# A change to a kernel

A Trainium2 kernel in raw Bass. Each change is traced through the code before it is run; then its result is given, and at the end why.

## The inputs

From the reference program:

~~~python
kernel_name = 'mk_xattn_ffn_d1_seqx_r8_da9ce2'
~~~

The reference program's inputs, by name, type and shape:

~~~text
x: float32 [16, 64, 128]
ctx_1024: float32 [16, 64, 128]
L0_xattn_igate_kernel: float32 [384, 8]
L0_xattn_igate_bias: float32 [8]
L0_xattn_fgate_kernel: float32 [384, 8]
L0_xattn_fgate_bias: float32 [8]
L0_xattn_outnorm_weight: float32 [8, 16]
L0_ffn_g1: float32 [128]
L0_ffn_be1: float32 [128]
L0_ffn_mix_w: float32 [128, 128]
L0_ffn_mix_b: float32 [128]
L0_ffn_g2: float32 [128]
L0_ffn_be2: float32 [128]
L0_ffn_router_w: float32 [128, 8]
L0_ffn_w1: float32 [8, 128, 512]
L0_ffn_b1: float32 [8, 512]
L0_ffn_w2: float32 [8, 512, 128]
L0_ffn_b2: float32 [8, 128]
~~~

## The kernel

This version passes the check below. Parts that the changes do not touch are left out, as marked.

~~~python
from contextlib import ExitStack
import concourse.bass as bass
from concourse import mybir
ALU = mybir.AluOpType
ACT = mybir.ActivationFunctionType
AX = mybir.AxisListType
F32 = mybir.dt.float32
F32R = mybir.dt.float32r
BF16 = mybir.dt.bfloat16
B, S, E, NH = 16, 64, 128, 8
DH = E // NH
NT = B * S // 128
NX, F = 8, 512
FC = F // 128
TOK = B * S
RS_WRITTEN = [0, 1, 2, 4, 5, 7, 8, 9]
W0, W1, W2, W3, W4, W5, W6, W7 = 11, 23, 3, 0, 2, 4, 1, 4
B1_AT, G1_AT, G2_AT, B2_AT, NVEC = 0, NX * FC, NX * FC + 2, NX * FC + 4, NX * FC + 4 + NX
NEG = -1.0e30
LOWEST = -3.0e38
UW = DH + 2
EARLY, LAST = 2, NX * FC - 1
T_BANK, Z_BANK = (4, 3), (5, 2)
ORDER = [jp * (NT // 2) + jh for jh in range(NT // 2) for jp in range(2)]
class Steps:
    def __init__(self, engine, sem):
        self.engine, self.sem, self.n = engine, sem, 0
    def mark(self, instruction):
        instruction.then_inc(self.sem, 1)
        self.n += 1
    def wait(self):
        self.engine.wait_ge(self.sem, self.n)
    def then(self, instruction):
        self.mark(instruction)
        self.wait()
def build(nc, x, ctx_in, ig_k, ig_b, fg_k, fg_b, onorm_w, g1, be1, mix_w, mix_b, g2, be2,
          router_w, w1, b1, w2, b2, out):
    stack = ExitStack()
    with stack:
        def sb(name, shape, dt=F32):
            return stack.enter_context(nc.sbuf_tensor(name, shape, dt))
        def sem(name):
            return stack.enter_context(nc.semaphore(name))
        ident = sb("ident", [128, 128])
        ident_r = sb("ident_r", [128, 128], F32R)
        ident_bf = sb("ident_bf", [128, 128], BF16)
        eye2 = sb("eye2", [128, S])
# ... lines 48 to 55 left out
        zeros = sb("zeros", [128, S])
# ... lines 57 to 63 left out
        k_m = comb_all[:, 4:6].rearrange("p a (j g b t) -> p (a j) g b t", g=2, b=2, t=S)
# ... lines 65 to 71 left out
        vecs = sb("vecs", [NVEC, 128])
        vecs_t = sb("vecs_t", [128, NVEC])
# ... lines 74 to 89 left out
        a_blk = sb("a_blk", [128, 2, NT * NH])
        c_blk = sb("c_blk", [128, 2, NT * NH])
        top_a = sb("top_a", [128, S])
        top_hi = sb("top_hi", [128, S], F32R)
        top_lo = sb("top_lo", [128, S], F32R)
        m_full = sb("m_full", [128, S])
# ... lines 96 to 99 left out
        cmat = sb("cmat", [128, 2, NH, S])
# ... lines 101 to 150 left out
        comb_dram = nc.dram_tensor("comb_dram", (NX, TOK), F32, kind="Internal").ap()
        ps = stack.enter_context(nc.psum_tensor("ps", [128, 8, 512], F32))
        names = (
# ... lines 154 to 158 left out
            "a_k a_q a_v2 a_exp a_ln a_cblk a_em a_dec a_usq a_rs a_nrow a_zn a_nt a_n2 a_rexp a_combt a_h a_hi a_vecs a_id "
            "a_ct t_ctx t_q t_gates t_cs t_at t_ct t_em t_vecs t_l t_qk t_pv t_nrow t_z t_n2 t_router t_combt "
            "t_up t_down t_acc t_fin"
        ).split()
        s = {n: sem(n) for n in names}
        ld_raw = [s["ld_raw0"], s["ld_raw1"]]
        def u_half(half):
            v = ps[:, 4 + 2 * half:6 + 2 * half, 0:2 * NH * UW]
            return v.rearrange("p j (c d) -> p j c d", d=UW)
        blk = (stack.enter_context(nc.Block()))
        xv = x.rearrange("(j b) s (g e) -> b s j g e", b=2, g=2)
        cv = ctx_in.rearrange("(j b) s (g e) -> b s j g e", b=2, g=2)
        x1v = x1.rearrange("p j (g e) -> p j g e", g=2)
        cxv = cx.rearrange("p j (g e) -> p j g e", g=2)
        x2v = x.rearrange("(jp t) s e -> jp s t e", jp=2)
        outv = out.rearrange("(jp t) s e -> jp s t e", jp=2)
        def load_raw(eng, e, slot):
            if isinstance(e, int):
                a, b = w1[e], w2[e]
            else:
                a, b = w1[bass.ds(e, 1), :, :].squeeze(0), w2[bass.ds(e, 1), :, :].squeeze(0)
            eng.dma_start(raw[:, slot, 0:F], a).then_inc(ld_raw[slot], 16)
            eng.dma_start(raw[:, slot, F:2 * F].rearrange("p (c d) -> p c d", c=FC),
                          b.rearrange("(c p) d -> p c d", p=128)).then_inc(ld_raw[slot], 16)
        def q_diag(engine, n, done, own_wait=False):
            j = ORDER[n]
            engine.wait_ge(s["a_q"], j // 4 + 1)
            engine.wait_ge(s["c_small"], 3)
            if n >= 4:
                engine.wait_ge(s["t_qk"], n - 3)
            for rh in range(2):
                rows = slice(64 * rh, 64 * rh + 64)
                for g in range(2):
                    engine.tensor_tensor(qd[rows, n % 4, g], q_t[rows, j, rh ^ g, None, :].to_broadcast([64, 4, S]),
                                         e4[rows, :, None].to_broadcast([64, 4, S]), ALU.mult).then_inc(done, 1)
                if own_wait:
                    engine.wait_ge(done, 4 * (n // 2) + 2 * (rh + 1))
        @blk.sync
        def _(sp):
            sp.dma_start(x1v[0:64], xv[0]).then_inc(s["ld_x"], 16)
            for g in range(2):
                sp.dma_start(x1v[64:128, :, 1 - g], xv[1, :, :, g]).then_inc(s["ld_x"], 16)
            sp.dma_start(cxv[0:64], cv[0]).then_inc(s["ld_ctx"], 16)
            for g in range(2):
                sp.dma_start(cxv[64:128, :, 1 - g], cv[1, :, :, g]).then_inc(s["ld_ctx"], 16)
            for half in range(2):
                for n, kern in ((0, fg_k), (1, ig_k)):
                    sp.dma_start(wg[64 * half:64 * half + 64, :, :, 8 * n:8 * n + 8],
                                 kern.rearrange("(c g r) h -> r c g h", c=3, g=2)).then_inc(s["ld_gate"], 16)
            for n, bias in ((0, fg_b), (1, ig_b)):
                sp.dma_start(gbias[:, 8 * n:8 * n + 8],
                             bias.rearrange("(a h) -> a h", a=1).to_broadcast([128, NH])).then_inc(s["ld_gate"], 16)
            for jp in range(2):
                sp.dma_start(x2[64 * jp:64 * jp + 64], x2v[jp]).then_inc(s["ld_x2"], 16)
            load_raw(sp, 0, 0)
            sp.dma_start(vecs[B1_AT:G1_AT, :], b1.rearrange("e (c f) -> (e c) f", f=128)).then_inc(s["ld_vecs"], 16)
            for n, v in enumerate((g1, be1, g2, be2)):
                sp.dma_start(vecs[G1_AT + n:G1_AT + n + 1, :], v.rearrange("(a n) -> a n", a=1)).then_inc(s["ld_vecs"], 16)
            sp.dma_start(vecs[B2_AT:NVEC, :], b2).then_inc(s["ld_vecs"], 16)
            sp.dma_start(onw[:], onorm_w.rearrange("h d -> (h d)").rearrange("(a n) -> a n", a=1)
                         .to_broadcast([128, E])).then_inc(s["ld_onw"], 16)
            sp.dma_start(mixw[:], mix_w).then_inc(s["ld_mix"], 16)
            sp.dma_start(mixb[:], mix_b.rearrange("(a n) -> a n", a=1)).then_inc(s["ld_mix"], 16)
            sp.dma_start(rw[:], router_w).then_inc(s["ld_rw"], 16)
            load_raw(sp, 1, 1)
            def load_next(e, slot):
                sp.wait_ge(s["v_whi"], e - 1)
                sp.wait_ge(s["p_wlo"], e - 1)
                load_raw(sp, e, slot)
            load_next(2, 0)
            load_next(3, 1)
            sp.wait_ge(s["a_combt"], 2)
            sp.dma_start(comb_dram, comb_t[:]).then_inc(s["comb_out"], 16)
            sp.wait_ge(s["comb_out"], 16)
            for done, e0, n in ((s["comb_first"], 0, 2), (s["comb_rest"], 2, NX - 2)):
                sp.dma_start(comb_all[:, e0:e0 + n, :],
                             comb_dram[e0:e0 + n, :].rearrange("(a e) t -> a e t", a=1)
                             .to_broadcast([128, n, TOK])).then_inc(done, 16)
            with sp.Fori(2, NX // 2) as i:
                for slot in range(2):
                    load_next(2 * i + slot, slot)
            for half in range(2):
                h4 = slice(4 * half, 4 * half + 4)
                sp.wait_ge(s["v_fin"], half + 1)
                for jp in range(2):
                    sp.dma_start(outv[jp, :, h4], fin[64 * jp:64 * jp + 64, h4]).then_inc(s["out_done"], 16)
            sp.wait_ge(s["out_done"], 64)
        @blk.gpsimd
        def _(pool):
# ... lines 248 to 255 left out
            pool.wait_ge(s["c_ident"], 1)
            pool.tensor_tensor(eye2[:], ident[:, 0:S], ident[:, S:128], ALU.add).then_inc(s["c_small"], 1)
            k.then(pool.affine_select(out=tri[:], in_=tri[:], compare_op=ALU.is_ge, fill=0.0, base=0,
                                      pattern=[[1, 128]], channel_multiplier=-1))
# ... lines 260 to 265 left out
            k.then(pool.tensor_scalar(e8[:], e8[:], DH ** -0.5, None, ALU.mult))
            pool.tensor_tensor(e4[:], e8[:, 0:4], e8[:, 4:8], ALU.add).then_inc(s["c_small"], 1)
            pool.affine_select(out=head_of_row[:], in_=head_of_row[:], compare_op=ALU.is_equal, fill=0.0, base=0,
                               pattern=[[-1, NH], [-NH, 16]], channel_multiplier=1).then_inc(s["c_masks"], 1)
# ... lines 270 to 284 left out
                pool.wait_ge(s["c_v2zero"], b + 2)
            def weigh_heads(half):
                pool.wait_ge(s["v_uc"], half + 1)
                pool.tensor_tensor(ucw[:, 4 * half:4 * half + 4], uc[:, half].rearrange("p (t e) -> p t e", e=E),
                                   onw[:, None, :].to_broadcast([128, 4, E]), ALU.mult).then_inc(s["p_ucw"], 1)
            def first_norm(half):
                pool.wait_ge(s["v_mr1"], half + 1)
                for i in range(4):
                    pool.tensor_scalar(y0[:, 4 * half + i], x_mid[:, 4 * half + i], r1[:, half, 0, i:i + 1],
                                       mr1[:, half, 0, i:i + 1], ALU.mult, ALU.add).then_inc(s["p_y0"], 1)
            def w_low(e, slot):
                pool.wait_ge(s["v_whi"], e + 1)
                pool.tensor_tensor(w_lo[:, slot, :], raw[:, slot, :], w_hi[:, slot, :].bitcast(F32), ALU.subtract
                                   ).then_inc(s["p_wlo"], 1)
            q_diag(pool, 1, s["p_qd"], own_wait=True)
            q_diag(pool, 3, s["p_qd"], own_wait=True)
            q_diag(pool, 5, s["p_qd"], own_wait=True)
            w_low(0, 0)
            q_diag(pool, 7, s["p_qd"], own_wait=True)
            pool.wait_ge(s["ld_onw"], 16)
            weigh_heads(0)
            w_low(1, 1)
            weigh_heads(1)
            first_norm(0)
            first_norm(1)
            with pool.Fori(1, NX // 2) as i:
                for slot in range(2):
                    w_low(2 * i + slot, slot)
        @blk.scalar
        def _(act):
            act.preload_act_table_set("natural_log_exp_and_others")
            act.wait_ge(s["c_ident"], 1)
            act.activation(ident_r[:], ident[:], ACT.Copy).then_inc(s["a_id"], 1)
            act.activation(ident_bf[:], ident[:], ACT.Copy).then_inc(s["a_id"], 1)
            def rsqrt_guess(u, k, n):
                act.wait_ge(s["v_rs"], RS_WRITTEN[k])
                act.activation(rs_ln[:, u, 0:n], rs_in[:, u, 0:n], ACT.Ln).then_inc(s["a_rs"], 1)
                act.wait_ge(s["a_rs"], 2 * k - 1)
                act.activation(rs_0[:, u, 0:n], rs_ln[:, u, 0:n], ACT.Exp, scale=-0.5).then_inc(s["a_rs"], 1)
            rsqrt_guess(0, 1, NT)
            for a in range(2):
                act.wait_ge(s["t_ctx"], 4 * (a + 1))
                act.activation(c_t[:, 4 * a:4 * a + 4].rearrange("p j b t -> p (j b t)"), ps[:, 2 + a, :],
                               ACT.Copy).then_inc(s["a_ct"], 1)
            for a in range(2):
                act.wait_ge(s["t_q"], 4 * (a + 1))
                act.activation(q_t[:, 4 * a:4 * a + 4].rearrange("p j b t -> p (j b t)"), ps[:, a, :],
                               ACT.Copy).then_inc(s["a_q"], 1)
            act.wait_ge(s["c_kzero"], 1)
            kv = k_m.rearrange("p (a j) g b t -> p a j g b t", a=2)
            pv = ps[:, 2:4, :].rearrange("p a (j b t) -> p a j b t", j=4, b=2)
            for a in range(2):
                for rh in range(2):
                    for b in range(2):
                        act.activation(kv[64 * rh:64 * rh + 64, a, :, rh ^ b, b, :],
                                       pv[64 * rh:64 * rh + 64, a, :, b, :], ACT.Copy).then_inc(s["a_k"], 1)
            act.wait_ge(s["v_absf"], 1)
            act.activation(ef[:], absf[:], ACT.Exp, scale=-1.0).then_inc(s["a_exp"], 1)
            act.wait_ge(s["a_exp"], 1)
            act.activation(lnf[:], ef[:], ACT.Ln, bias=1.0).then_inc(s["a_ln"], 1)
            act.wait_ge(s["c_v2zero"], 3)
            cb = cx.rearrange("p j (g h d) -> p j g h d", g=2, h=4)
            act.activation(v2[0:64, :, :, 0, 0:DH], cx[0:64].rearrange("p j (h d) -> p j h d", h=NH),
                           ACT.Copy).then_inc(s["a_v2"], 1)
            act.wait_ge(s["t_cs"], 1)
            act.wait_ge(s["v_a"], 2)
            act.wait_ge(s["c_blkzero"], 2)
            for b in range(2):
                act.activation(c_blk[64 * b:64 * b + 64, b, :], ps[64 * b:64 * b + 64, 5, 0:64],
                               ACT.Copy).then_inc(s["a_cblk"], 1)
            act.wait_ge(s["t_vecs"], 1)
            act.activation(vecs_t[:], ps[:, 7, 256:256 + NVEC], ACT.Copy).then_inc(s["a_vecs"], 1)
            for g in range(2):
                act.activation(v2[64:128, :, 4 * g:4 * g + 4, 1, 0:DH], cb[64:128, :, 1 - g],
                               ACT.Copy).then_inc(s["a_v2"], 1)
            act.wait_ge(s["c_pick"], 1)
            act.activation(pick_r[:], pick[:], ACT.Copy).then_inc(s["a_id"], 1)
            def decay(j):
                act.wait_ge(s["t_l"], j + 1)
                if j >= 2:
                    act.wait_ge(s["v_c"], j - 1)
                act.activation(dec[:, j % 2, :], ps[:, j % 2, :], ACT.Exp).then_inc(s["a_dec"], 1)
            def centred_squares(half):
                act.wait_ge(s["v_uc"], half + 1)
                act.activation(usq[:, half, :], uc[:, half, :], ACT.Square).then_inc(s["a_usq"], 1)
            def centre_first(out, src, bias, scale, sem_a):
                for i in range(4):
                    act.activation(out[:, i], src[:, i], ACT.Identity, bias=bias[:, i:i + 1],
                                   scale=scale[:, i:i + 1]).then_inc(sem_a, 1)
            def affine_t(half, out, col, sem_t, sem_a):
                act.wait_ge(sem_t, 4 * (half + 1))
                act.activation(out[:, 512 * half:512 * half + 512], ps[:, T_BANK[half], :], ACT.Identity,
                               bias=vecs_t[:, col + 1:col + 2], scale=vecs_t[:, col:col + 1]).then_inc(sem_a, 1)
            for n in range(NT):
                if n == 6:
                    rsqrt_guess(1, 2, 32)
                decay(n)
                if n == 0:
                    act.wait_ge(s["t_em"], 2)
                    act.activation(em[:].rearrange("p jh b h -> p b jh h"),
                                   ps[:, 6, 128:192].rearrange("p (b jh h) -> p b jh h", b=2, h=NH),
                                   ACT.Exp, scale=-1.0).then_inc(s["a_em"], 1)
                if n == 5:
                    centred_squares(0)
            rsqrt_guess(3, 3, 8)
            centred_squares(1)
            rsqrt_guess(2, 4, 32)
            act.wait_ge(s["v_mr1"], 1)
            centre_first(nrow, x_mid, mr1[:, 0, 1], r1[:, 0, 1], s["a_nrow"])
            affine_t(0, n_t, G1_AT, s["t_nrow"], s["a_nt"])
            rsqrt_guess(4, 5, 8)
            affine_t(1, n_t, G1_AT, s["t_nrow"], s["a_nt"])
            rsqrt_guess(5, 6, 4)
            act.wait_ge(s["v_mr2"], 1)
            centre_first(zn, ps[:, Z_BANK[0], :].rearrange("p (i e) -> p i e", e=E), mr2[:], r2[:, 0:4], s["a_zn"])
            rsqrt_guess(6, 7, 4)
# ... lines 401 to 443 left out
        def _(dve):
            k = Steps(dve, s["v_chain"])
            dve.memset(zeros[:], 0.0).then_inc(s["v_small"], 1)
            for e in range(NX):
                m = dve.memset(rank[:, e:e + 1], float(NX - e))
            m.then_inc(s["v_small"], 1)
            dve.memset(ones_row[:], 1.0).then_inc(s["v_small"], 1)
            dve.memset(k_m, 0.0).then_inc(s["c_kzero"], 1)
            dve.memset(a_blk[:], 0.0).then_inc(s["c_blkzero"], 1)
            dve.memset(c_blk[:], 0.0).then_inc(s["c_blkzero"], 1)
            dve.wait_ge(s["ld_x"], 48)
            for j in range(NT):
                dve.bn_stats(stats[:, j], x1[:, j]).then_inc(s["v_stats"], 1)
            for j in range(NT):
                dve.wait_ge(s["v_stats"], j + 1)
                dve.bn_aggr(mv[:, j], stats[:, j]).then_inc(s["v_stats"], 1)
            def rsqrt_begin(u, n, mark=True):
                k.mark(dve.tensor_scalar(rs_h[:, u, 0:n], rs_in[:, u, 0:n], -0.5, None, ALU.mult))
            def rsqrt_end(u, n, guess, dst, times=None):
                dve.wait_ge(s["a_rs"], 2 * guess)
                r0 = rs_0[:, u, 0:n]
                k.mark(dve.tensor_tensor(rs_t[:, u, 0:n], r0, r0, ALU.mult))
                if times is not None:
                    k.mark(dve.tensor_tensor(rs_q[:, u, 0:n], r0, times, ALU.mult))
                    r0 = rs_q[:, u, 0:n]
                k.wait()
                k.then(dve.tensor_tensor(rs_h[:, u, 0:n], rs_t[:, u, 0:n], rs_h[:, u, 0:n], ALU.mult))
                dve.scalar_tensor_tensor(out=dst, in0=rs_h[:, u, 0:n], scalar=1.5, in1=r0, op0=ALU.add,
                                         op1=ALU.mult).then_inc(s["v_newton"], 1)
            dve.wait_ge(s["v_stats"], 2 * NT)
            dve.tensor_scalar(rs_in[:, 0, 0:NT], mv[:, :, 1], 1e-5, None, ALU.add).then_inc(s["v_rs"], 1)
            dve.wait_ge(s["v_rs"], 1)
            rsqrt_begin(0, NT)
# ... lines 477 to 481 left out
            dve.wait_ge(s["ld_gate"], 96)
            dve.tensor_tensor(wc[0:64], wg[0:64, 1], wg[0:64, 2], ALU.add).then_inc(s["v_wc"], 1)
            for b in range(2):
                dve.tensor_tensor(wc[64:128, b], wg[64:128, 1, 1 - b], wg[64:128, 2, 1 - b], ALU.add
# ... lines 486 to 490 left out
            dve.tensor_reduce(vsum[:].rearrange("p j h -> p (j h)"), cx.rearrange("p j (h d) -> p (j h) d", d=DH),
                              axis=AX.X, op=ALU.add).then_inc(s["v_vsum"], 1)
            q_diag(dve, 0, s["v_qd"])
            dve.wait_ge(s["t_gates"], NT)
            dve.tensor_tensor(gates[:], ps[:, 4, 0:128].rearrange("p (j g) -> p j g", g=16),
                              gbias[:, None, :].to_broadcast([128, NT, 16]), ALU.add).then_inc(s["v_gates"], 1)
            dve.wait_ge(s["v_gates"], 1)
            dve.scalar_tensor_tensor(out=absf[:], in0=gates[:, :, 0:8], scalar=-1.0, in1=gates[:, :, 0:8],
                                     op0=ALU.mult, op1=ALU.max).then_inc(s["v_absf"], 1)
            dve.wait_ge(s["v_vsum"], 1)
            dve.wait_ge(s["c_v2zero"], 3)
# ... lines 502 to 509 left out
            dve.wait_ge(s["c_masks"], 3)
            dve.tensor_reduce(h8[:], head_of_row[:], axis=AX.X, op=ALU.add).then_inc(s["v_h8"], 1)
            dve.wait_ge(s["t_cs"], 1)
            for b in range(2):
                rows = slice(64 * b, 64 * b + 64)
                dve.tensor_tensor(a_blk[rows, b].rearrange("p (j h) -> p j h", h=NH), gates[rows, :, 8:16],
                                  ps[rows, 5, 0:64].rearrange("p (j h) -> p j h", h=NH), ALU.subtract
                                  ).then_inc(s["v_a"], 1)
            dve.wait_ge(s["v_a"], 2)
            for b in range(2):
                rows = slice(64 * b, 64 * b + 64)
                dve.tensor_copy(a_hi[rows, :], a_blk[rows, b]).then_inc(s["v_ahl"], 1)
            dve.wait_ge(s["v_ahl"], 2)
            for b in range(2):
                rows = slice(64 * b, 64 * b + 64)
                dve.tensor_tensor(a_lo[rows, :], a_blk[rows, b], a_hi[rows, :].bitcast(F32), ALU.subtract
                                  ).then_inc(s["v_ahl"], 1)
            dve.wait_ge(s["t_at"], 1)
            dve.tensor_tensor_scan(out=top_a[:], data0=zeros[:], data1=ps[:, 6, 0:64], initial=LOWEST,
                                   op0=ALU.add, op1=ALU.max).then_inc(s["v_scan"], 1)
            dve.wait_ge(s["v_scan"], 1)
            k.then(dve.tensor_copy(top_hi[:], top_a[:]))
            k.then(dve.tensor_tensor(top_lo[:], top_a[:], top_hi[:].bitcast(F32), ALU.subtract))
            dve.wait_ge(s["v_h8"], 1)
            for src, dst in ((top_hi, topx_hi), (top_lo, topx_lo)):
                dve.scalar_tensor_tensor(out=dst[:], in0=src[:, None, :].bitcast(F32).to_broadcast([128, NH, S]),
                                         scalar=-1.0, in1=h8[:, :, None].to_broadcast([128, NH, S]),
                                         op0=ALU.mult, op1=ALU.mult).then_inc(s["v_topx"], 1)
            dve.wait_ge(s["t_ct"], 1)
            dve.tensor_tensor(m_full[:], ps[:, 7, 0:64], top_a[:], ALU.add).then_inc(s["v_m"], 1)
            def weigh(j):
                dve.wait_ge(s["t_qk"], j + 1)
                dve.wait_ge(s["a_dec"], j + 1)
                if j >= 2:
                    dve.wait_ge(s["t_pv"], j - 1)
                dve.tensor_tensor(cmat[:, j % 2].rearrange("p h s -> p (h s)"), ps[:, 2 + j % 2, :],
                                  dec[:, j % 2, :], ALU.mult).then_inc(s["v_c"], 1)
            def w_high(e, slot):
                if not (isinstance(e, int) and e < 2):
                    dve.wait_ge(s["t_down"], FC * e - FC)
                dve.tensor_scalar(b1_now[:, slot, :], vecs_t[:, bass.ds(FC * e, FC)], 1.0, None, ALU.mult
                                  ).then_inc(s["v_b1"], 1)
                dve.wait_ge(ld_raw[slot], e_loaded(e, slot))
                dve.tensor_scalar(w_hi[:, slot, :], raw[:, slot, :], 1.0, None, ALU.mult).then_inc(s["v_whi"], 1)
            def e_loaded(e, slot):
                return (e - slot) * 16 + 32
            def heads_centre(half):
                u = u_half(half)
                sums = u[:, :, :, DH]
                v = lambda t: t[:, half].rearrange("p (j c) -> p j c", j=2)
                dve.wait_ge(s["t_pv"], 4 * (half + 1))
# ... lines 561 to 563 left out
                k.then(dve.scalar_tensor_tensor(out=v(t1), in0=sums, scalar=-1.0, in1=emv,
                                                op0=ALU.mult, op1=ALU.max))
                k.mark(dve.tensor_tensor(v(nrm), sums, v(t1), ALU.max))
                ucv = uc[:, half].rearrange("p (j c d) -> p j c d", j=2, d=DH)
                dve.tensor_tensor(ucv, u[:, :, :, 0:DH], v(hmean)[:, :, :, None].to_broadcast([128, 2, 16, DH]),
# ... lines 569 to 573 left out
            def heads_norm(half, guess):
                u = 1 + half
                dve.wait_ge(s["v_uc"], half + 1)
                dve.wait_ge(s["a_usq"], half + 1)
                k.then(dve.tensor_reduce(v16[:, half], usq[:, half].rearrange("p (c d) -> p c d", d=DH), axis=AX.X,
                                         op=ALU.add))
                k.then(dve.tensor_tensor(hv[:, half], v16[:, half], rn2[:, half], ALU.mult))
                dve.tensor_scalar(rs_in[:, u, :], hv[:, half], 1.0 / DH, 1e-6, ALU.mult, ALU.add
                                  ).then_inc(s["v_rs"], 1)
                dve.wait_ge(s["v_rs"], RS_WRITTEN[guess])
                rsqrt_begin(u, 32)
            def heads_scale(half, guess):
                rsqrt_end(1 + half, 32, guess, hf[:, half], rn[:, half])
                dve.wait_ge(s["v_newton"], guess)
                dve.wait_ge(s["p_ucw"], half + 1)
                h4 = slice(4 * half, 4 * half + 4)
                k.mark(dve.tensor_tensor(att[:, h4].rearrange("p t (h d) -> p (t h) d", d=DH),
                                         ucw[:, h4].rearrange("p t (h d) -> p (t h) d", d=DH),
                                         hf[:, half, :, None].to_broadcast([128, 32, DH]), ALU.mult))
            def heads_add(half):
                h4 = slice(4 * half, 4 * half + 4)
                dve.wait_ge(s["ld_x2"], 32)
                k.wait()
                k.then(dve.tensor_tensor(x_mid[:, h4], att[:, h4], x2[:, h4], ALU.add))
            def tile_stats(half, st, out, src, sem_v):
                for i in range(4):
                    dve.bn_stats(st[:, 4 * half + i], src[:, i]).then_inc(sem_v, 1)
                for i in range(4):
                    t = 4 * half + i
                    dve.wait_ge(sem_v, 8 * half + i + 1)
                    dve.bn_aggr(out[:, t], st[:, t]).then_inc(sem_v, 1)
                dve.wait_ge(sem_v, 8 * half + 8)
            def norms_stats(half, guess):
                h4, u = slice(4 * half, 4 * half + 4), 3 + half
                tile_stats(half, st1, mv1, x_mid[:, h4], s["v_mv1"])
                dve.tensor_scalar(rs_in[:, u, 0:4], mv1[:, h4, 1], 1e-5, None, ALU.add).then_inc(s["v_rs"], 1)
                dve.tensor_scalar(rs_in[:, u, 4:8], mv1[:, h4, 1], 1.0 + 1e-5, 1e-10, ALU.mult, ALU.add
                                  ).then_inc(s["v_rs"], 1)
                dve.wait_ge(s["v_rs"], RS_WRITTEN[guess])
                rsqrt_begin(u, 8)
            def norms_out(half, guess):
                rsqrt_end(3 + half, 8, guess, r1[:, half].rearrange("p a t -> p (a t)"))
                dve.wait_ge(s["v_newton"], guess)
                m = mv1[:, None, 4 * half:4 * half + 4, 0].to_broadcast([128, 2, 4])
                dve.scalar_tensor_tensor(out=mr1[:, half], in0=m, scalar=-1.0, in1=r1[:, half],
                                         op0=ALU.mult, op1=ALU.mult).then_inc(s["v_mr1"], 1)
                if half == 1:
                    for i in range(4):
                        t = 4 * half + i
                        dve.tensor_scalar(nrow[:, t], x_mid[:, t], mv1[:, t, 0:1], r1[:, half, 1, i:i + 1],
                                          ALU.subtract, ALU.mult).then_inc(s["v_nrow"], 1)
            def z_of(half):
                return ps[:, Z_BANK[half], :].rearrange("p (i e) -> p i e", e=E)
            def mixed_stats(half, guess):
                h4, u = slice(4 * half, 4 * half + 4), 5 + half
                dve.wait_ge(s["t_z"], half + 1)
                tile_stats(half, st2, mv2, z_of(half), s["v_mv2"])
                dve.tensor_scalar(rs_in[:, u, 0:4], mv2[:, h4, 1], 1e-5, None, ALU.add).then_inc(s["v_rs"], 1)
                dve.wait_ge(s["v_rs"], RS_WRITTEN[guess])
                rsqrt_begin(u, 4)
            def mixed_out(half, guess):
                h4 = slice(4 * half, 4 * half + 4)
                rsqrt_end(5 + half, 4, guess, r2[:, h4])
                dve.wait_ge(s["v_newton"], guess)
                if half == 0:
                    dve.scalar_tensor_tensor(out=mr2[:], in0=mv2[:, h4, 0], scalar=-1.0, in1=r2[:, h4],
                                             op0=ALU.mult, op1=ALU.mult).then_inc(s["v_mr2"], 1)
                    return
                for t in range(4 * half, 4 * half + 4):
                    dve.tensor_scalar(zn[:, t], z_of(half)[:, t - 4], mv2[:, t, 0:1], r2[:, t:t + 1],
                                      ALU.subtract, ALU.mult).then_inc(s["v_zn"], 1)
            def residual(half):
                h4 = slice(4 * half, 4 * half + 4)
                if half == 0:
                    dve.wait_ge(s["a_zn"], 4)
                dve.tensor_tensor(base[:, h4], z_of(half), x_mid[:, h4], ALU.add).then_inc(s["v_base"], 1)
            def low_n2(half):
                cols = slice(512 * half, 512 * half + 512)
                dve.wait_ge(s["a_n2"], 2 * (half + 1))
                dve.tensor_tensor(n2_lo[:, cols], n2[:, cols], n2_hi[:, cols].bitcast(F32), ALU.subtract
                                  ).then_inc(s["v_n2lo"], 1)
            q_diag(dve, 2, s["v_qd"])
            dve.wait_ge(s["ld_mix"], 32)
            dve.wait_ge(s["c_ident"], 1)
            dve.tensor_tensor(mixw[:], mixw[:], ident[:], ALU.add).then_inc(s["v_mixw"], 1)
            weigh(0)
            weigh(1)
            q_diag(dve, 4, s["v_qd"])
            dve.wait_ge(s["a_vecs"], 1)
            w_high(0, 0)
            weigh(2)
            w_high(1, 1)
            weigh(3)
            q_diag(dve, 6, s["v_qd"])
            weigh(4)
            heads_centre(0)
            weigh(5)
# ... lines 671 to 690 left out
            def h_low(g_base, g):
                n = g_base + g
                dve.wait_ge(s["a_hi"], n + 1)
                if not (isinstance(g_base, int) and n < 4):
                    dve.wait_ge(s["t_down"], n - 3)
                dve.tensor_tensor(h_lo[:, g % 4, :], h_f[:, g % 2, :], h_hi[:, g % 4, :].bitcast(F32),
                                  ALU.subtract).then_inc(s["v_lo"], 1)
            logits = ps[:, 6, 0:64].rearrange("p (t e) -> p t e", e=NX)
            wide = lambda n: rsm[:, n, :, None].to_broadcast([128, NT, NX])
            dve.wait_ge(s["t_router"], NT)
            dve.tensor_reduce(rsm[:, 0], logits, axis=AX.X, op=ALU.max).then_inc(s["v_rt"], 1)
            dve.wait_ge(s["v_rt"], 1)
            dve.tensor_tensor(rt[:, 0], logits, wide(0), ALU.subtract).then_inc(s["v_rt"], 1)
# ... lines 704 to 709 left out
            def first_largest(prob, mx, same, ranked, best, onehot):
                k.then(dve.tensor_reduce(rsm[:, mx], rt[:, prob], axis=AX.X, op=ALU.max))
                k.then(dve.tensor_tensor(rt[:, same], rt[:, prob], wide(mx), ALU.is_equal))
                k.then(dve.tensor_tensor(rt[:, ranked], rt[:, same], rank_b, ALU.mult))
                k.then(dve.tensor_reduce(rsm[:, best], rt[:, ranked], axis=AX.X, op=ALU.max))
                k.then(dve.tensor_tensor(rt[:, onehot], rt[:, ranked], wide(best), ALU.is_equal))
# ... lines 716 to 722 left out
            def weigh_y(e, slot, dst=part):
                bank = 6 - 2 * slot
                dve.wait_ge(s["t_down"], 4 * e + 4)
                if dst is part:
                    dve.wait_ge(s["v_comb_e"], 2 * e)
                dve.scalar_tensor_tensor(out=dst, in0=ps[:, bank:bank + 2, :].rearrange("p a n -> p (a n)"),
                                         scalar=vecs_t[:, bass.ds(B2_AT + e, 1)],
                                         in1=comb_all[:, bass.ds(e, 1), :].squeeze(1), op0=ALU.add, op1=ALU.mult
                                         ).then_inc(s["v_comb_e"], 1 if dst is part else 2)
            def add_y(e):
                dve.wait_ge(s["v_comb_e"], 2 * e + 1)
                dve.tensor_tensor(acc, part, acc, ALU.add).then_inc(s["v_comb_e"], 1)
            for g in range(1, 5):
                h_low(0, g)
# ... lines 737 to 770 left out
            def base_add(half):
                h4 = slice(4 * half, 4 * half + 4)
                dve.wait_ge(s["v_base"], 2 + half)
                dve.wait_ge(s["t_acc"], half + 1)
                dve.tensor_tensor(base[:, h4], ps[:, 6 + half, :].rearrange("p (t e) -> p t e", e=E), base[:, h4],
                                  ALU.add).then_inc(s["v_base"], 1)
            def result(half):
                h4 = slice(4 * half, 4 * half + 4)
                dve.wait_ge(s["v_base"], 3 + half)
                dve.wait_ge(s["t_fin"], half + 1)
                dve.tensor_tensor(fin[:, h4], ps[:, half, :].rearrange("p (t e) -> p t e", e=E), base[:, h4],
                                  ALU.add).then_inc(s["v_fin"], 1)
            base_add(0)
            dve.wait_ge(s["v_comb_e"], 2 * NX - 2)
# ... lines 785 to 795 left out
        def _(pe):
            def keep_busy(n, bank):
                for _ in range(n):
                    pe.matmul(ps[:, bank, :], ident_bf[:], ident_bf[:, None, :].to_broadcast([128, 4, 128]),
                              start=True, stop=True)
# ... lines 801 to 807 left out
            for j in range(NT):
                pe.wait_ge(s["v_q"], j + 1)
                pe.transpose(ps[:, j // 4, 128 * (j % 4):128 * (j % 4) + 128], qn[:, j], ident[:]
                             ).then_inc(s["t_q"], 1)
            def gate_part(rows, w, j, first):
                for b in range(2):
                    m = pe.matmul(ps[64 * b:64 * b + 64, 4, 16 * j:16 * j + 16], rows[:, j, b], w[:, b],
                                  start=first and j == 0, stop=True, skip_group_check=True)
                return m
            pe.wait_ge(s["v_wc"], 3)
            for j in range(NT):
                if j % 4 == 0:
                    pe.wait_ge(s["a_ct"], j // 4 + 1)
                gate_part(c_t, wc, j, True)
            pe.wait_ge(s["v_wq"], 3)
            for j in range(NT):
                if j % 4 == 0:
                    pe.wait_ge(s["a_q"], j // 4 + 1)
                gate_part(q_t, wq, j, False).then_inc(s["t_gates"], 1)
            def scores(n):
                j = ORDER[n]
                pe.wait_ge(s["p_qd"] if n % 2 else s["v_qd"], 4 * (n // 2 + 1))
                if n >= 2:
                    pe.wait_ge(s["v_c"], n - 1)
                for g in range(2):
                    m = pe.matmul(ps[:, 2 + n % 2, 256 * g:256 * g + 256], k_m[:, j, g].rearrange("p b t -> p (b t)"),
                                  qd[:, n % 4, g].rearrange("p h s -> p (h s)"), start=True, stop=True)
                m.then_inc(s["t_qk"], 1)
            def log_decay(n):
                j = ORDER[n]
                o = ps[:, n % 2, :]
                if n >= 2:
                    pe.wait_ge(s["a_dec"], n - 1)
                pk = pick_r[:, j].rearrange("p b t -> p (b t)")
                wide_a = lambda t: t[:, NH * j:NH * j + NH, None].to_broadcast([128, NH, S])
                pe.matmul(o, ident_r[:], wide_a(a_hi), start=True, stop=False)
                pe.matmul(o, ident_r[:], wide_a(a_lo), start=False, stop=False)
                pe.matmul(o, ident_bf[:], later_bf[:, None, :].to_broadcast([128, NH, S]), start=False, stop=False)
                if n == 0:
                    pe.wait_ge(s["v_topx"], 2)
                pe.matmul(o, pk, topx_hi[:].rearrange("p h s -> p (h s)"), start=False, stop=False)
                pe.matmul(o, pk, topx_lo[:].rearrange("p h s -> p (h s)"), start=False, stop=True
                          ).then_inc(s["t_l"], 1)
            def values(n):
                j = ORDER[n]
                jp, jh = j // 4, j % 4
                pe.wait_ge(s["v_c"], n + 1)
                for h in range(NH):
                    o = ps[64 * jp:64 * jp + 64, 4 + jh, 0:2 * NH * UW].rearrange(
                        "p (b h d) -> p b h d", b=2, h=NH)[:, :, h, :]
                    m = pe.matmul(o, cmat[:, n % 2, h], v2[:, j, h], start=True, stop=True)
                m.then_inc(s["t_pv"], 1)
            pe.wait_ge(s["a_k"], 8)
            scores(0)
            pe.wait_ge(s["v_logf"], 1)
            pe.wait_ge(s["c_small"], 3)
            pe.matmul(ps[:, 5, 0:64], tri[:], logf[:].rearrange("p j h -> p (j h)"), start=True, stop=True
                      ).then_inc(s["t_cs"], 1)
            pe.wait_ge(s["ld_vecs"], 96)
            pe.transpose(ps[:, 7, 256:256 + NVEC], vecs[:], ident[0:NVEC, 0:NVEC]).then_inc(s["t_vecs"], 1)
            pe.wait_ge(s["v_a"], 2)
            pe.matmul(ps[:, 6, 0:64], a_blk[:].rearrange("p b c -> p (b c)"), eye2[:], start=True, stop=True
                      ).then_inc(s["t_at"], 1)
            pe.wait_ge(s["a_cblk"], 2)
            pe.wait_ge(s["a_vecs"], 1)
            pe.matmul(ps[:, 7, 0:64], c_blk[:].rearrange("p b c -> p (b c)"), eye2[:], start=True, stop=True
                      ).then_inc(s["t_ct"], 1)
            scores(1)
            pe.wait_ge(s["v_ahl"], 4)
            pe.wait_ge(s["a_id"], 3)
            pe.wait_ge(s["c_masks"], 3)
            log_decay(0)
            pe.wait_ge(s["v_m"], 1)
            iv = ident[:].rearrange("p (b jp jh h) -> p jp b jh h", b=2, jh=4, jp=2)
            for jp in range(2):
                pe.matmul(ps[64 * jp:64 * jp + 64, 6, 128:192], m_full[:], iv[:, jp], start=True, stop=True
                          ).then_inc(s["t_em"], 1)
            log_decay(1)
            pe.wait_ge(s["a_v2"], 3)
            pe.wait_ge(s["v_vsum"], 4)
            for j in range(NT):
                if j == 4:
                    pe.wait_ge(s["a_em"], 1)
                values(j)
                if j + 2 < NT:
                    scores(j + 2)
                    log_decay(j + 2)
            def token_tile(t):
                return slice(128 * (t % 4), 128 * (t % 4) + 128)
            def transpose_tiles(half, src, sem_src, sem_t, between=0):
                for i in range(4):
                    pe.wait_ge(sem_src, i + 1)
                    pe.transpose(ps[:, T_BANK[half], token_tile(i)], src[:, 4 * half + i], ident[:]
                                 ).then_inc(sem_t, 1)
                    keep_busy(between, 1)
            def mix(half):
                o = ps[:, Z_BANK[half], :]
                pe.matmul(o, ones_row[:], mixb[:, None, :].to_broadcast([1, 4, E]), start=True, stop=False,
                          skip_group_check=True)
                pe.wait_ge(s["a_nt"], half + 1)
                for t in range(4 * half, 4 * half + 4):
                    pe.matmul(o[:, token_tile(t)], n_t[:, 128 * t:128 * t + 128], mixw[:], start=False, stop=True,
                              skip_group_check=True)
            def add_y0(half):
                pe.wait_ge(s["p_y0"], 4 * (half + 1))
                pe.matmul(ps[:, Z_BANK[half], :], ident[:], y0[:, 4 * half:4 * half + 4].rearrange("p t e -> p (t e)"),
                          start=False, stop=True, skip_group_check=True).then_inc(s["t_z"], 1)
            def route(half):
                pe.wait_ge(s["a_n2"], 2 * half + 1)
                for t in range(4 * half, 4 * half + 4):
                    pe.matmul(ps[:, 6, NX * t:NX * t + NX], n2[:, 128 * t:128 * t + 128], rw[:], start=True,
                              stop=True).then_inc(s["t_router"], 1)
            pe.wait_ge(s["v_uc"], 1)
            pe.wait_ge(s["v_mixw"], 1)
            pe.wait_ge(s["a_dec"], NT)
            pe.wait_ge(s["v_c"], NT)
            keep_busy(W1, 1)
            transpose_tiles(0, nrow, s["a_nrow"], s["t_nrow"], between=1)
# ... lines 926 to 990 left out
            def combine_t():
                pe.wait_ge(s["a_hi"], EARLY + 1)
                pe.wait_ge(s["v_comb"], 1)
                for t in range(NT):
                    pe.transpose(ps[0:NX, 4 + t // 4, token_tile(t)], comb[:, t], ident[:]).then_inc(s["t_combt"], 1)
            def turn(g_base, g):
                if isinstance(g_base, int) and (g_base + g + 2 > LAST or g_base + g + 2 == EARLY):
# ... lines 998 to 1006 left out
                elif g % FC == 0 and not (isinstance(g_base, int) and g_base + g == 0):
                    if isinstance(g_base, int):
                        done = 2 * ((g_base + g) // FC - 2) + 1
                    else:
                        done = 4 * expert_pair + 2 * (g // FC) - 3
                    pe.wait_ge(s["v_comb_e"], done)
                down(g_base, g)
            for g in range(8):
# ... lines 1015 to 1017 left out
            with pe.Fori(1, NX // 2 - 1) as expert_pair:
                for g in range(8):
                    turn(8 * expert_pair, g)
            def to_tokens(src, half, bank, done):
                for t in range(4 * half, 4 * half + 4):
                    m = pe.transpose(ps[:, bank, token_tile(t)], src[:, 128 * t:128 * t + 128], ident[:])
                m.then_inc(done, 1)
            for g in range(7):
                turn(NX * FC - 8, g)
# ... lines 1027 to 1033 left out
INPUTS = ["x", "ctx_1024", "L0_xattn_igate_kernel", "L0_xattn_igate_bias", "L0_xattn_fgate_kernel",
# ... lines 1035 to 1037 left out
def kernel(**inputs):
# ... lines 1039 to 1043 left out
    for name in INPUTS:
        a = np.ascontiguousarray(inputs[name])
        arrays[f"in_{name}"] = a
        args.append(nc.dram_tensor(f"in_{name}", a.shape, mybir.dt.from_np(a.dtype), kind="ExternalInput").ap())
    out = nc.dram_tensor("out", (B, S, E), F32, kind="ExternalOutput").ap()
# ... lines 1049 to 1052 left out
~~~

## The check

Each version is built for the chip and then run in the instruction-level simulator with its race detector on. The run must end, and the outputs must be finite and agree with the reference within bounds. A version can fail by a data race, a semaphore race, a deadlock, NaN or inf, wrong values, a read of memory that it has not written, or a refusal by the build. The simulator fills memory that was never written with NaN and refuses most reads of bytes that still belong to an earlier tile. The race detector takes semaphore waits and drains, with what follows from them, as order. Queue order serves between TensorE's matmuls and transposes, except in the row-tile case below; on another engine it does not order a compute instruction's write after an earlier compute instruction's read, whatever the distance. It also counts as data races, when nothing orders them, two engines on one PSUM bank and 32-partition quadrant, reads included; two matmuls from different row tiles of one tiling mode into one bank and quadrant; and two Pool instructions in which different Q7 cores both read or both write the same 16 partitions, the cores being counted from each operand's start partition. A wait on an engine's compute instruction covers its earlier compute instructions. Most reads of SBUF or PSUM bytes last written under another tensor's name are refused, padding included.

## Change 1, to the kernel above

~~~diff
--- before.py
+++ after.py
@@ -15,10 +15,13 @@
 TOK = B * S
 RS_WRITTEN = [0, 1, 2, 4, 5, 7, 8, 9]
 W0, W1, W2, W3, W4, W5, W6, W7 = 11, 23, 3, 0, 2, 4, 1, 4
+P0, P1 = 1, 2
 B1_AT, G1_AT, G2_AT, B2_AT, NVEC = 0, NX * FC, NX * FC + 2, NX * FC + 4, NX * FC + 4 + NX
 NEG = -1.0e30
 LOWEST = -3.0e38
 UW = DH + 2
+SCORE_BANK = (2, 3, 6, 7, 2, 3, 2, 3)
+BY_POOL = (1, 2, 3, 5, 7)
 EARLY, LAST = 2, NX * FC - 1
 T_BANK, Z_BANK = (4, 3), (5, 2)
 ORDER = [jp * (NT // 2) + jh for jh in range(NT // 2) for jp in range(2)]
@@ -180,6 +183,8 @@
             eng.dma_start(raw[:, slot, 0:F], a).then_inc(ld_raw[slot], 16)
             eng.dma_start(raw[:, slot, F:2 * F].rearrange("p (c d) -> p c d", c=FC),
                           b.rearrange("(c p) d -> p c d", p=128)).then_inc(ld_raw[slot], 16)
+        def spread_before(n):
+            return sum((m in BY_POOL) == (n in BY_POOL) for m in range(n))
         def q_diag(engine, n, done, own_wait=False):
             j = ORDER[n]
             engine.wait_ge(s["a_q"], j // 4 + 1)
@@ -192,7 +197,7 @@
                     engine.tensor_tensor(qd[rows, n % 4, g], q_t[rows, j, rh ^ g, None, :].to_broadcast([64, 4, S]),
                                          e4[rows, :, None].to_broadcast([64, 4, S]), ALU.mult).then_inc(done, 1)
                 if own_wait:
-                    engine.wait_ge(done, 4 * (n // 2) + 2 * (rh + 1))
+                    engine.wait_ge(done, 4 * spread_before(n) + 2 * (rh + 1))
         @blk.sync
         def _(sp):
             sp.dma_start(x1v[0:64], xv[0]).then_inc(s["ld_x"], 16)
@@ -297,6 +302,7 @@
                 pool.tensor_tensor(w_lo[:, slot, :], raw[:, slot, :], w_hi[:, slot, :].bitcast(F32), ALU.subtract
                                    ).then_inc(s["p_wlo"], 1)
             q_diag(pool, 1, s["p_qd"], own_wait=True)
+            q_diag(pool, 2, s["p_qd"], own_wait=True)
             q_diag(pool, 3, s["p_qd"], own_wait=True)
             q_diag(pool, 5, s["p_qd"], own_wait=True)
             w_low(0, 0)
@@ -353,7 +359,7 @@
                 act.activation(c_blk[64 * b:64 * b + 64, b, :], ps[64 * b:64 * b + 64, 5, 0:64],
                                ACT.Copy).then_inc(s["a_cblk"], 1)
             act.wait_ge(s["t_vecs"], 1)
-            act.activation(vecs_t[:], ps[:, 7, 256:256 + NVEC], ACT.Copy).then_inc(s["a_vecs"], 1)
+            act.activation(vecs_t[:], ps[:, 1, 256:256 + NVEC], ACT.Copy).then_inc(s["a_vecs"], 1)
             for g in range(2):
                 act.activation(v2[64:128, :, 4 * g:4 * g + 4, 1, 0:DH], cb[64:128, :, 1 - g],
                                ACT.Copy).then_inc(s["a_v2"], 1)
@@ -382,7 +388,7 @@
                 if n == 0:
                     act.wait_ge(s["t_em"], 2)
                     act.activation(em[:].rearrange("p jh b h -> p b jh h"),
-                                   ps[:, 6, 128:192].rearrange("p (b jh h) -> p b jh h", b=2, h=NH),
+                                   ps[:, 5, 64:128].rearrange("p (b jh h) -> p b jh h", b=2, h=NH),
                                    ACT.Exp, scale=-1.0).then_inc(s["a_em"], 1)
                 if n == 5:
                     centred_squares(0)
@@ -525,7 +531,7 @@
                 dve.tensor_tensor(a_lo[rows, :], a_blk[rows, b], a_hi[rows, :].bitcast(F32), ALU.subtract
                                   ).then_inc(s["v_ahl"], 1)
             dve.wait_ge(s["t_at"], 1)
-            dve.tensor_tensor_scan(out=top_a[:], data0=zeros[:], data1=ps[:, 6, 0:64], initial=LOWEST,
+            dve.tensor_tensor_scan(out=top_a[:], data0=zeros[:], data1=ps[:, 0, 0:64], initial=LOWEST,
                                    op0=ALU.add, op1=ALU.max).then_inc(s["v_scan"], 1)
             dve.wait_ge(s["v_scan"], 1)
             k.then(dve.tensor_copy(top_hi[:], top_a[:]))
@@ -536,13 +542,13 @@
                                          scalar=-1.0, in1=h8[:, :, None].to_broadcast([128, NH, S]),
                                          op0=ALU.mult, op1=ALU.mult).then_inc(s["v_topx"], 1)
             dve.wait_ge(s["t_ct"], 1)
-            dve.tensor_tensor(m_full[:], ps[:, 7, 0:64], top_a[:], ALU.add).then_inc(s["v_m"], 1)
+            dve.tensor_tensor(m_full[:], ps[:, 1, 0:64], top_a[:], ALU.add).then_inc(s["v_m"], 1)
             def weigh(j):
                 dve.wait_ge(s["t_qk"], j + 1)
                 dve.wait_ge(s["a_dec"], j + 1)
                 if j >= 2:
                     dve.wait_ge(s["t_pv"], j - 1)
-                dve.tensor_tensor(cmat[:, j % 2].rearrange("p h s -> p (h s)"), ps[:, 2 + j % 2, :],
+                dve.tensor_tensor(cmat[:, j % 2].rearrange("p h s -> p (h s)"), ps[:, SCORE_BANK[j], :],
                                   dec[:, j % 2, :], ALU.mult).then_inc(s["v_c"], 1)
             def w_high(e, slot):
                 if not (isinstance(e, int) and e < 2):
@@ -652,7 +658,6 @@
                 dve.wait_ge(s["a_n2"], 2 * (half + 1))
                 dve.tensor_tensor(n2_lo[:, cols], n2[:, cols], n2_hi[:, cols].bitcast(F32), ALU.subtract
                                   ).then_inc(s["v_n2lo"], 1)
-            q_diag(dve, 2, s["v_qd"])
             dve.wait_ge(s["ld_mix"], 32)
             dve.wait_ge(s["c_ident"], 1)
             dve.tensor_tensor(mixw[:], mixw[:], ident[:], ALU.add).then_inc(s["v_mixw"], 1)
@@ -826,11 +831,12 @@
                 gate_part(q_t, wq, j, False).then_inc(s["t_gates"], 1)
             def scores(n):
                 j = ORDER[n]
-                pe.wait_ge(s["p_qd"] if n % 2 else s["v_qd"], 4 * (n // 2 + 1))
-                if n >= 2:
-                    pe.wait_ge(s["v_c"], n - 1)
+                pe.wait_ge(s["p_qd"] if n in BY_POOL else s["v_qd"], 4 * (spread_before(n) + 1))
+                bank = SCORE_BANK[n]
+                if bank in SCORE_BANK[:n]:
+                    pe.wait_ge(s["v_c"], max(m for m in range(n) if SCORE_BANK[m] == bank) + 1)
                 for g in range(2):
-                    m = pe.matmul(ps[:, 2 + n % 2, 256 * g:256 * g + 256], k_m[:, j, g].rearrange("p b t -> p (b t)"),
+                    m = pe.matmul(ps[:, bank, 256 * g:256 * g + 256], k_m[:, j, g].rearrange("p b t -> p (b t)"),
                                   qd[:, n % 4, g].rearrange("p h s -> p (h s)"), start=True, stop=True)
                 m.then_inc(s["t_qk"], 1)
             def log_decay(n):
@@ -859,39 +865,45 @@
                 m.then_inc(s["t_pv"], 1)
             pe.wait_ge(s["a_k"], 8)
             scores(0)
+            keep_busy(P0, 7)
             pe.wait_ge(s["v_logf"], 1)
             pe.wait_ge(s["c_small"], 3)
             pe.matmul(ps[:, 5, 0:64], tri[:], logf[:].rearrange("p j h -> p (j h)"), start=True, stop=True
                       ).then_inc(s["t_cs"], 1)
+            keep_busy(P1, 7)
             pe.wait_ge(s["ld_vecs"], 96)
-            pe.transpose(ps[:, 7, 256:256 + NVEC], vecs[:], ident[0:NVEC, 0:NVEC]).then_inc(s["t_vecs"], 1)
+            pe.transpose(ps[:, 1, 256:256 + NVEC], vecs[:], ident[0:NVEC, 0:NVEC]).then_inc(s["t_vecs"], 1)
             pe.wait_ge(s["v_a"], 2)
-            pe.matmul(ps[:, 6, 0:64], a_blk[:].rearrange("p b c -> p (b c)"), eye2[:], start=True, stop=True
+            pe.matmul(ps[:, 0, 0:64], a_blk[:].rearrange("p b c -> p (b c)"), eye2[:], start=True, stop=True
                       ).then_inc(s["t_at"], 1)
             pe.wait_ge(s["a_cblk"], 2)
             pe.wait_ge(s["a_vecs"], 1)
-            pe.matmul(ps[:, 7, 0:64], c_blk[:].rearrange("p b c -> p (b c)"), eye2[:], start=True, stop=True
+            pe.matmul(ps[:, 1, 0:64], c_blk[:].rearrange("p b c -> p (b c)"), eye2[:], start=True, stop=True
                       ).then_inc(s["t_ct"], 1)
             scores(1)
+            scores(2)
             pe.wait_ge(s["v_ahl"], 4)
             pe.wait_ge(s["a_id"], 3)
             pe.wait_ge(s["c_masks"], 3)
+            pe.wait_ge(s["v_scan"], 1)
             log_decay(0)
             pe.wait_ge(s["v_m"], 1)
             iv = ident[:].rearrange("p (b jp jh h) -> p jp b jh h", b=2, jh=4, jp=2)
             for jp in range(2):
-                pe.matmul(ps[64 * jp:64 * jp + 64, 6, 128:192], m_full[:], iv[:, jp], start=True, stop=True
+                pe.matmul(ps[64 * jp:64 * jp + 64, 5, 64:128], m_full[:], iv[:, jp], start=True, stop=True
                           ).then_inc(s["t_em"], 1)
             log_decay(1)
+            scores(3)
             pe.wait_ge(s["a_v2"], 3)
             pe.wait_ge(s["v_vsum"], 4)
-            for j in range(NT):
-                if j == 4:
+            for n in range(NT):
+                if n == 2:
                     pe.wait_ge(s["a_em"], 1)
-                values(j)
-                if j + 2 < NT:
-                    scores(j + 2)
-                    log_decay(j + 2)
+                values(n)
+                if n + 4 < NT:
+                    scores(n + 4)
+                if n + 2 < NT:
+                    log_decay(n + 2)
             def token_tile(t):
                 return slice(128 * (t % 4), 128 * (t % 4) + 128)
             def transpose_tiles(half, src, sem_src, sem_t, between=0):
~~~

### Trace

1. The hunks in order.
   - Constants: `P0, P1 = 1, 2`, `SCORE_BANK = (2, 3, 6, 7, 2, 3, 2, 3)` and `BY_POOL = (1, 2, 3, 5, 7)` are added.
   - `spread_before(n)` counts earlier tiles spread by the same engine; `q_diag`'s own wait uses it.
   - Pool gains `q_diag(pool, 2, ...)`, which raises `p_qd`.
   - ACT reads `vecs_t` from bank 1 (was 7), and `em` from bank 5, columns 64:128 (was bank 6).
   - DVE's scan reads bank 0 (was 6), `m_full` reads bank 1 (was 7), and `weigh(j)` reads `SCORE_BANK[j]`.
   - DVE loses `q_diag(dve, 2, ...)`.
   - `scores(n)` takes new `p_qd`/`v_qd` values, a bank from the table, and a `v_c` wait only when that bank is reused.
   - PE: `keep_busy` into bank 7 twice; the transpose and the small matmuls move to banks 1, 0, 1 and 5; `scores(2)` and `scores(3)` are hoisted; a `v_scan` wait is added; the loop issues `values(n)`, `scores(n + 4)`, `log_decay(n + 2)`; the `a_em` wait moves from trip 4 to trip 2.

2. Are the spread counts right? Each `q_diag` makes 2 × 2 = 4 increments. For Pool n = 1, 2, 3, 5, 7 `spread_before` gives 0, 1, 2, 3, 4, so `scores` waits for `p_qd` 4, 8, 12, 16, 20. That is the order of Pool's calls. For DVE n = 0, 4, 6 it gives 0, 1, 2, so `v_qd` 4, 8, 12. Pool's own waits are 2/4, 6/8, 10/12, 14/16 and 18/20. All agree with the increments.

3. Can a `qd` slot be overwritten early? Slot 2 is first written by Pool's `q_diag` 2 and next by DVE's `q_diag` 6, which waits `t_qk >= 3`, that is `scores(2)`, whose own `p_qd` wait covers Pool's write. Slot 1 is rewritten after `t_qk >= 2`. Both are ordered. The removed DVE call took with it waits on `a_q` and `c_small`; DVE's `q_diag` 4 and 6 make those waits themselves.

4. Do the added Pool instructions conflict with neighbours? `q_diag` 1 ends with a wait for `p_qd` 4, and `q_diag` 2 for 8, so each row half is finished before the next starts. The two `g` instructions inside a half start on the same partitions, hence the same cores. Operands are in SBUF, which GpSimd may use.

5. Bank 0: the `a_blk` matmul overwrites columns that ACT read into `q_t`. The gate loop waited `a_q` 2 before it. DVE's scan waits `t_at`. `log_decay(0)` writes bank 0 after the new `pe.wait_ge(s["v_scan"], 1)`, so the scan's read is finished.

6. Bank 1: the `vecs` transpose follows the same `a_q` 2. The `c_blk` matmul waits `a_vecs` 1, so ACT's read has ended. `m_full` waits `t_ct`, and `log_decay(1)` follows the `v_m` wait. No pair is left unordered there.

7. Bank 5: `t_em` matmuls write columns 64:128. DVE's reads end at `v_a` 2, ACT's at `a_cblk` 2, both awaited by PE. The start clears written-bits of columns 0:64 too, but those are already consumed. `values(2)` (j = 1, jh = 1) is the first `values` in bank 5, and covers columns 0:288; trip 2 now waits `a_em` 1. That wait closes the overwrite of the `em` input.

8. Banks 6 and 7: `keep_busy` writes bank 7 before `scores(3)`, all by PE with full rows, and queue order serves between TensorE instructions. `ident_bf` is covered by `a_k` 8, later on ACT than `a_id` 2. `scores(2)` has bank 6 and `scores(3)` bank 7. `values(4)` enters bank 6 after `v_c` 5, `values(6)` enters bank 7 after `v_c` 7, so `weigh(2)` and `weigh(3)` have read. The left-out PE opening lines cannot be checked for bank 7.

9. Now the loop waits. `scores(n)` waits for the latest earlier tile in the same bank, plus one. n = 4: bank 2, m = 0, `v_c` 1. n = 5: bank 3, m = 1, `v_c` 2. n = 6: bank 2, used by m = 0 and m = 4, so `v_c` 5. n = 7: bank 3, m = 5, `v_c` 6. Can PE get `v_c` 5 where it asks for it?

10. Trip n = 0: `values(0)` needs `v_c` 1. `weigh(0)` has `t_qk` 1 and `a_dec` 1 from `log_decay(0)`. `scores(4)` needs `v_qd` 8, DVE's `q_diag` 4, after `weigh(1)`, whose `log_decay(1)` is already issued. `log_decay(2)` needs `a_dec` 1. `t_l` reaches 3.

11. Trip n = 1: `values(1)` needs `v_c` 2. `scores(5)` needs `p_qd` 16 and `v_c` 2; Pool's `q_diag` 5 needs only `t_qk` 2. `log_decay(3)` needs `a_dec` 2. `t_l` reaches 4, `t_pv` 2, `t_qk` 6.

12. Trip n = 2: `a_em` 1 arrives, since ACT needs only `t_l` 1 and `t_em` 2. `values(2)` needs `v_c` 3: `weigh(2)` has `t_qk` 3, `a_dec` 3 and `t_pv` 1. It runs, and `t_pv` becomes 3. Then `scores(6)`: `v_qd` 12 comes from `q_diag` 6 on DVE, after `weigh(3)`, which has `t_qk` 4, `a_dec` 4 (from `t_l` 4 and `v_c` 2) and `t_pv` 2. That wait passes with `v_c` at 4.

13. Next `scores(6)` waits `v_c` 5, so for `weigh(4)`. `weigh(4)` executes `dve.wait_ge(s["a_dec"], j + 1)`, that is 5. The fifth `a_dec` comes from ACT's `decay(4)`, which first waits `t_l` 5. The fifth `t_l` comes from `log_decay(4)`, which stands after `scores(6)` in the same trip: `if n + 4 < NT: scores(n + 4)` precedes `if n + 2 < NT: log_decay(n + 2)`. The PE sequencer is held at the wait, so `log_decay(4)` is never issued.

14. Could another increment break the cycle? `t_l` rises only at the last matmul of `log_decay`, called so far for 0, 1, 2, 3. `a_dec` rises only in `decay`. `v_c` rises only in `weigh`, and DVE's lines from `weigh(0)` to `weigh(4)` are all printed, with no other increment. The left-out DVE part follows `weigh(5)`, behind the blocked instruction. The old loop asked `scores(6)` for `v_c` 5 only in trip 4, after `log_decay(4)` and `log_decay(5)`; asking in trip 2 is what closes the cycle. PE waits for DVE, DVE for ACT, ACT for PE. The Trainium skill's page on debugging hangs names such an unsatisfiable set of semaphore waits as a cause of a hang.

15. Weighing: the bank moves and the spread counts are ordered, and no race was found in the printed lines before trip 2. The cycle at `scores(6)` depends on no timing and is met on every schedule. The forecast is that PE, DVE and ACT stop in trip n = 2 with `v_c` at 4, `a_dec` at 4 and `t_l` at 4.

Verdict before the run: it deadlocks (chance of passing: 2 in 100).

### Result

The version deadlocked.

~~~text
DeadlockException: Deadlock detected!
simulate(): machine quiescent with 53 timeline(s) still parked — deadlock:
  core 0 I-1324: parked on SemWait { wait: SyncWait { sync_type: semaphore, id: 143, ant_name: Some("v_c"), wait_mode: sem_ge_imm, wait_value: Some(5), wait_reg: None }, receive_overhead_ns: 29 }
  core 0 I-220: parked on SemWait { wait: SyncWait { sync_type: semaphore, id: 149, ant_name: Some("v_uc"), wait_mode: sem_ge_imm, wait_value: Some(1), wait_reg: None }, receive_overhead_ns: 35 }
[cut]
~~~

## Trying a fix

Step 13 found it: I-1324, parked on `v_c` 5, fits PE's `scores(6)` in trip n = 2. I-220, at `v_uc` 1, fits Pool's `weigh_heads(0)`, starved downstream; other parked lines are cut. Issuing `log_decay(n + 2)` before `scores(n + 4)` opens the cycle and keeps every bank.

~~~diff
--- before.py
+++ after.py
@@ -901,8 +901,8 @@
                     pe.wait_ge(s["a_em"], 1)
                 values(n)
+                if n + 2 < NT:
+                    log_decay(n + 2)
                 if n + 4 < NT:
                     scores(n + 4)
-                if n + 2 < NT:
-                    log_decay(n + 2)
             def token_tile(t):
                 return slice(128 * (t % 4), 128 * (t % 4) + 128)
~~~

In trip 2 `log_decay(4)` needs `a_dec` 3, then lets `weigh(4)` raise `v_c` to 5. In trip 3 `values(3)` gives `heads_centre(0)` its `t_pv` 4 and `log_decay(5)` lets `weigh(5)` raise `v_c` to 6 for `scores(7)`. No count or bank changes. The remaining risk is a fault hidden behind the deadlock, in the left-out lines or the later reuse of banks 6 and 7; it weighs little. Chance of passing: 88 in 100.

The patched version passed the check.

The run confirms the reorder: the patched version, not run on a chip, passed the check, so nothing that it reports lay hidden behind the deadlock. The patch cures the fault and keeps the hoisted scores, their banks and all four reuse waits. In trips 0 and 1 `scores(4)` and `scores(5)` now stand behind `log_decay(2)` and `log_decay(3)`, whose waits for `a_dec` 1 and 2 are already met: `values(0)` and `values(1)` waited for `v_c` 1 and 2, which `weigh` raises only after those counts. By the printed waits, swapping the two calls in trips 2 and 3 alone would also open the cycle (not run). No run tested another hunk alone.

## Why change 1 failed

The deciding rule comes from the code: a wait must not stand ahead, on its own queue, of the instruction its increment depends on. Before the change the distance protected these lines: `scores(j + 2)` and `log_decay(j + 2)` were issued in one trip for one tile, so the bank-reuse wait always named a tile whose decay was already issued. The Trainium skill's page on debugging hangs lists unsatisfiable semaphore waits as a cause of hangs. A chip would hang too (not run).

The trace in hindsight. The forecast of a deadlock was right, and steps 12 and 13 decided it; recounted, their values hold.
Step 11 is false in "Pool's `q_diag` 5 needs only `t_qk` 2": it also waits for `a_q` 2 and `c_small` 3, both already met by Pool's `q_diag` 1, besides its own `p_qd` waits, so nothing changes.
Step 8 left the unprinted PE lines before bank 7's first printed `keep_busy` open. The patched version, which keeps those `keep_busy` calls, settles that doubt for the checker only. No second fault showed.

To carry over. When a change moves a wait ahead on its queue, as a loop that issues work further ahead does, write down each wait's value and follow its producer chain through every engine. If the chain needs an instruction issued later on the waiting queue, the order deadlocks on every schedule.
